# A change to a kernel

A Trainium2 kernel in raw Bass. Each change is traced through the code before it is run; then its result is given, and at the end why.

## The inputs

The reference program's inputs, by name, type and shape:

~~~text
x: float32 [6250, 64]
src: int32 [206250]
dst: int32 [206250]
edge_attr_48: float32 [206250, 48]
edge_type_3: int32 [206250]
L0_gnn_u: float32 [1, 16]
L0_gnn_W1: float32 [112, 256]
L0_gnn_b1: float32 [256]
L0_gnn_W2: float32 [256, 64]
L0_gnn_b2: float32 [64]
L1_gnn_W: float32 [128, 64]
L1_gnn_b: float32 [64]
L2_gnn_W_att: float32 [64, 512]
L2_gnn_att_src: float32 [8, 64]
L2_gnn_att_dst: float32 [8, 64]
L2_gnn_bias_att: float32 [64]
L2_gnn_W1: float32 [64, 128]
L2_gnn_b1: float32 [128]
L2_gnn_W2: float32 [128, 64]
L2_gnn_b2: float32 [64]
L2_gnn_ln1_g: float32 [64]
L2_gnn_ln1_b: float32 [64]
L2_gnn_ln2_g: float32 [64]
L2_gnn_ln2_b: float32 [64]
L3_gnn_W_rel: float32 [3, 64, 64]
L3_gnn_W_self: float32 [64, 64]
L3_gnn_b_self: float32 [64]
~~~

## The kernel

This version passes the check below. Parts that the changes do not touch are left out, as marked.

~~~python
import concourse.bass as bass
from concourse import mybir
from contextlib import ExitStack
f32, i32, bf16 = mybir.dt.float32, mybir.dt.int32, mybir.dt.bfloat16
ALU = mybir.AluOpType
ACT = mybir.ActivationFunctionType
X = mybir.AxisListType.X
P = 128
D = 64
FE = 48
HEADS = 8
HD = HEADS * D
HALF = 26
NACC = 4
JB = 7
BD = 16
GROUP = 4
QUAD = 8
# ... lines 19 to 29 left out
BN = 4
# ... lines 31 to 39 left out
class Chain:
    KINDS = ("c", "hw", "sw") + tuple(f"side{n}{t}" for n in range(4) for t in ("", "hw"))
    UNIT = {k: 1 if k == "c" or k[-1].isdigit() else 16 for k in KINDS}
    def __init__(self, nc, ctx, name, loops=0):
        self.nc, self.ctx, self.name = nc, ctx, name
# ... lines 45 to 47 left out
        self.sem = {k: self.ctx.enter_context(self.nc.semaphore(f"{self.name}_{k}")) for k in sorted(used)}
# ... lines 49 to 54 left out
    def add(self, engine, fn, kind="c", n=1, join=False):
# ... lines 56 to 59 left out
    def run(self, engine, eng):
        run_lanes([self], engine, eng)
    def emit(self, engine, eng, i):
        total, count = self.total(), dict.fromkeys(self.KINDS, 0)
        count["c"] = 1 if self.loops else 0
        before = "c"
        for n_step, (e, fn, kind, n, join) in enumerate(self.steps):
            if e == engine:
                if count[before]:
                    eng.wait_ge(self.sem[before], i * total[before] + count[before])
                elif n_step and self.prev:
# ... lines 71 to 108 left out
def build(nc, x, src, dst, edge_attr, edge_type, w0a, b0a, w0b, b0b, w1, b1, watt, att_s, att_d, batt, wf1, bf1, wf2,
# ... lines 110 to 124 left out
    KW = -(-KP // P)
# ... lines 126 to 133 left out
    HP = P // 2
# ... lines 135 to 161 left out
    with top:
        def sb(name, shape, dt=f32, ctx=top):
            return ctx.enter_context(nc.sbuf_tensor(name, shape, dt))
        def sem(name, into=None):
            if into is None:
                return top.enter_context(nc.semaphore(name))
            into.append(nc.alloc_semaphore(name))
            return into[-1]
# ... lines 170 to 173 left out
        ps = [banks[:, b, :] for b in range(8)]
# ... lines 175 to 189 left out
        run = [sb(f"run{h}", [P, HALF, D]) for h in range(2)]
        idx = [sb(f"idx{h}", [P, HALF], i32) for h in range(2)]
        row4_i = sb("quad_row", [P, J], i32)
        def bc(ap, shape):
            return ap.to_broadcast(shape)
        def normalise(ch, dst_t, src_t, tmp, relu=True, gain=None, shift=None):
# ... lines 196 to 200 left out
            ch.add(V, lambda e, i: e.tensor_tensor(dst_t[:, :, :], src_t[:, :, :], bc(s3, full), ALU.subtract))
# ... lines 202 to 277 left out
        def clear_floats(e, i):
# ... lines 279 to 282 left out
            return e.memset(run[1][:, :, :], 0.0)
# ... lines 284 to 358 left out
        before = sb("before", [P, 1], f32, nd)
# ... lines 360 to 432 left out
        def padding(e, i):
            e.scalar_tensor_tensor(pad4[0:HI, :], num4[0:HI, :], float(P), cnt4[0:HI, :], ALU.mult, ALU.subtract)
# ... lines 435 to 495 left out
        tail0.add(V, lambda e, i: e.scalar_tensor_tensor(skip4[:, :], k4[:, :], float(P), skip4[:, :], ALU.mult,
                                                         ALU.subtract))
# ... lines 498 to 503 left out
        with ExitStack() as ctx:
# ... lines 505 to 557 left out
            with nc.Block() as block:
                @block.sync
                def _(e):
                    def load(i, h, last=False):
# ... lines 562 to 569 left out
                        else:
                            e.dma_start(attr[h][:, :, :], attr_v[:, bass.ds(t0, HALF), :]).then_inc(s_attr[h], 16)
                    def load_rows(i, h):
                        hh = i * 2 + h
                        e.wait_ge(s_psrc, hh * NG + NG)
                        e.dma_start(srow[h][:, :], srct_d[bass.ds(hh * HALF * P, HS * P)].partition_broadcast(P))\
# ... lines 576 to 595 left out
                    tail0.run("sync", e)
                @block.tensor
                def _(e):
# ... lines 599 to 615 left out
                    with e.Fori(0, LOOPS) as i:
                        for h in range(2):
                            hh = i * 2 + h
                            e.wait_ge(s_stage, hh + 1)
                            def sums(k):
# ... lines 621 to 638 left out
                            for k in range(NG - 1):
                                sums(k)
# ... lines 641 to 644 left out
                            sums(NG - 1)
# ... lines 646 to 653 left out
                    tail0.run("tensor", e)
                @block.vector
                def _(e):
# ... lines 657 to 693 left out
                    def rest_one(hh, h):
                        e.wait_ge(s_high, 2 * hh + 1)
                        e.wait_ge(s_spread, hh * NZ + 1)
                        e.tensor_tensor(left0[0], pack[h][:, HS:HALF, :], high0[0], ALU.subtract).then_inc(s_left, 1)
                    def rest_two(hh, h):
                        e.wait_ge(s_high, 2 * hh + 2)
                        e.wait_ge(s_left, 2 * hh + 3)
                        e.tensor_tensor(left0[1], left0[0], high0[1], ALU.subtract).then_inc(s_left, 1)
# ... lines 702 to 714 left out
                    with e.Fori(0, LOOPS) as i:
                        for h in range(2):
# ... lines 717 to 738 left out
                            e.scalar_tensor_tensor(tgt[:, :], sfs[h][:, :], dumprow[:, 0:1], dups[h][:, :],
                                                   ALU.subtract, ALU.mult).then_inc(s_dup, 1)
# ... lines 741 to 750 left out
                    tail0.run("vector", e)
                @block.scalar
                def _(e):
# ... lines 754 to 764 left out
                    def negated(hh):
                        e.wait_ge(s_hot, hh * NG + 1)
                        for n, t in enumerate((dlo, dhi)):
                            last = e.activation(away[n][:, :], t[:, bass.ds(hh * HALF, HALF)], ACT.Copy, scale=-1.0)
                        last.then_inc(s_away, 1)
                    def hots(hh, h, k):
# ... lines 771 to 775 left out
                        for n, w in enumerate((P, HI)):
                            for r in range(a, b):
                                last = e.activation(gap[n][:, r - a, :], iota[:, 0:w], ACT.Square, bias=away[n][:, r:r + 1])
                        last.then_inc(s_gap, 1)
                        e.wait_ge(s_gap, hh * NG + k + 1)
                        e.activation(ohlo[h][:, a:b, :], gap[0][:, 0:b - a, :], ACT.Relu, bias=one[:, 0:1], scale=-1.0)
                        e.activation(ohhi[h][:, a:b, :], gap[1][:, 0:b - a, :], ACT.Relu, bias=one[:, 0:1], scale=-1.0)\
# ... lines 783 to 789 left out
                    def digits_of(hh, h):
                        e.wait_ge(s_spread, hh * NZ + 1)
                        e.copy(dig[1 - h][:, :, :], digs[:, bass.ds((hh + 1) * NZ * (ZA + 1), NZ * (ZA + 1))]
# ... lines 793 to 796 left out
                    with e.Fori(0, LOOPS) as i:
                        for h in range(2):
                            hh = i * 2 + h
                            e.wait_ge(s_tgt, hh + 2)
                            e.copy(sfs[1 - h][:, :], src0f[:, bass.ds((hh + 1) * HALF, HS)]).then_inc(s_stage, 1)
# ... lines 802 to 824 left out
                    tail0.run("scalar", e)
                @block.gpsimd
                def _(e):
# ... lines 828 to 831 left out
                    with e.Fori(0, LOOPS) as i:
                        for h in range(2):
# ... lines 834 to 836 left out
                            for r in range(HS):
# ... lines 838 to 840 left out
                                e.indirect_dma_start(acc_d[k], bass.IndirectOffsetOnAxis(ap=idx[h][:, r:r + 1], axis=0),
# ... lines 842 to 849 left out
        with ExitStack() as ctx:
# ... lines 851 to 867 left out
            (s_par, s_x, s_qx, s_vx, s_rx, s_b, s_z, s_ct, s_ctc, s_up, s_hid, s_down, s_y, s_qy, s_vy, s_ry, s_h,
# ... lines 869 to 872 left out
            wide = [P, JB, D]
            def span(c):
                return slice(c * JB, (c + 1) * JB)
            def per(t, n, c):
                return bc(t[:, n, span(c)].unsqueeze(2), wide)
            with nc.Block() as block:
# ... lines 879 to 893 left out
                def _(e):
                    for w in range(KW4):
                        for t, d in ((src_w4, srcp_d), (dst_w4, dstp_d)):
                            e.indirect_dma_start(t[:, w * P:(w + 1) * P], None, d.rearrange("(a b) -> a b", b=P),
                                                 bass.IndirectOffsetOnAxis(ap=first4_i[:, w:w + 1], axis=1))\
                             .then_inc(s_win4[w // 5], 16)
                @block.vector
                def _(e):
# ... lines 902 to 909 left out
                    def scale(s_r, s_v, n, c, to, s_to):
# ... lines 911 to 915 left out
                    def means(c):
                        e.wait_ge(s_agg[c], 16 * NACC)
                        n0 = 8 * c
                        a, cn, sc = agg[:, span(c), :], cntz[:, span(c)], st[:, span(c)]
                        for k in range(1, NACC):
                            if k > 1:
                                e.wait_ge(s_z, n0 + k - 1)
                            e.tensor_tensor(a, a, accs[k][:, span(c), :], ALU.add).then_inc(s_z, 1)
                        e.wait_ge(s_z, n0 + 3)
# ... lines 925 to 927 left out
                        e.wait_ge(s_z, n0 + 4)
                        e.tensor_scalar(sc, cn, 1.0, None, ALU.max).then_inc(s_z, 1)
                        e.wait_ge(s_z, n0 + 6)
                        e.reciprocal(sc, sc).then_inc(s_z, 1)
                        e.wait_ge(s_z, n0 + 7)
                        e.tensor_tensor(both[:, span(c), D:D + FE], agg[:, span(c), 0:FE],
                                        bc(sc.unsqueeze(2), [P, JB, FE]), ALU.mult).then_inc(s_z, 1)
                    def x_centre(c):
# ... lines 936 to 939 left out
                        e.tensor_tensor(xs[:, span(c), :], xs[:, span(c), :], bc(b0b_s[:, :].unsqueeze(1), wide), ALU.add)\
                         .then_inc(s_x, 1)
                    def y_centre(c):
                        e.wait_ge(s_down, c + 1)
                        e.wait_ge(s_x, 3 * c + 3)
                        e.tensor_tensor(xs[:, span(c), :], xs[:, span(c), :], tiles(ps[6 + c % 2], JB), ALU.add)\
                         .then_inc(s_y, 1)
                        e.wait_ge(s_y, 3 * c + 1)
                        e.wait_ge(s_b, c + 1)
                        centre(s_y, 1, c, 3 * c + 1)
# ... lines 950 to 952 left out
                    for t in range(NCH + 2):
# ... lines 954 to 962 left out
                        if t < NCH:
                            scale(s_rx, s_vx, 0, t, both[:, span(t), 0:D], s_b)
                        if t >= 2:
                            scale(s_ry, s_vy, 1, t - 2, hs[:, span(t - 2), :], s_h)
                @block.scalar
                def _(e):
# ... lines 969 to 973 left out
                    def root(s_v, n, c, s_to):
                        e.wait_ge(s_v, 2 * c + 2)
                        e.activation(var[:, n, span(c)], var[:, n, span(c)], ACT.Sqrt, bias=eps[:, 0:1], scale=1.0 / D)\
# ... lines 977 to 983 left out
                    def relu(c):
                        for k, (a, b) in enumerate(PARTS):
# ... lines 986 to 988 left out
                            for n in range(2):
                                last = e.activation(hid[:, n, a * P:b * P], ps[2 + 2 * k + n][:, 0:(b - a) * P], ACT.Relu,
                                                    bias=b0a_s[:, n:n + 1])
# ... lines 992 to 995 left out
                    for t in range(NCH + 2):
# ... lines 997 to 1000 left out
                        if t >= 2:
                            square(s_y, 3 * (t - 2) + 3, 1, t - 2, s_qy, s_vy)
# ... lines 1003 to 1009 left out
                def _(e):
                    e.wait_ge(s_par, 64)
                    for c in range(NCH):
# ... lines 1013 to 1029 left out
                        if c > 1:
                            e.wait_ge(s_y, 3 * (c - 2) + 1)
# ... lines 1032 to 1041 left out
        with ExitStack() as ctx:
# ... lines 1043 to 1065 left out
            sums = [sb(f"quad_running{k}", [P, BN, HP], f32, ctx) for k in range(2)]
            fold = sb("fold_parts", [P, D], f32, ctx)
            outs = [t[:, 0:BN, :].rearrange("p d f -> p (d f)") for t in run]
# ... lines 1069 to 1094 left out
            with nc.Block() as block:
                @block.sync
                def _(e):
# ... lines 1098 to 1104 left out
                    def turn(e, i, s):
                        if real(i, s, 2):
                            e.wait_ge(s_postc, 2 * i + s)
                            e.dma_start(quad_d[bass.ds((2 * i + s - 2) * HP, HP), :], outs[s][0:HP, :])\
# ... lines 1109 to 1113 left out
                def _(e):
                    e.iota(colf[:, :], [[1, HB]], base=0, channel_multiplier=0, allow_small_or_imprecise_dtypes=True)\
                     .then_inc(s_cols, 1)
                    def gather(i, s):
# ... lines 1118 to 1121 left out
                        for u in range(GP):
# ... lines 1123 to 1125 left out
                            e.indirect_dma_start(grow[s][:, u, :], None, h1_d,
                                                 bass.IndirectOffsetOnAxis(ap=gidx[s][:, u:u + 1], axis=0))\
# ... lines 1128 to 1132 left out
                def _(e):
                    e.memset(sums[1][:, :, HP - 1], 0.0).then_inc(s_scan, 1)
# ... lines 1135 to 1142 left out
                    def unpack(w):
                        k = slice(w * P, (w + 1) * P) if isinstance(w, int) else bass.ds(w * P, P)
                        b = slice(w, w + 1) if isinstance(w, int) else bass.ds(w, 1)
                        e.wait_ge(s_wt, w + 1)
                        e.tensor_scalar(w_node[:, :], dst_w4[:, k], base4[:, b], None, ALU.subtract).then_inc(s_unp, 1)
# ... lines 1148 to 1158 left out
                    def split():
                        e.wait_ge(s_ld, 32)
                        for n in range(3):
# ... lines 1162 to 1165 left out
                            if n < 2:
                                e.wait_ge(s_split, 2 * n + 1)
                                e.tensor_tensor(h1r[:, :, :], left[:, :, :], parts4[:, :, n * D:(n + 1) * D], ALU.subtract)\
# ... lines 1169 to 1178 left out
                    def scan(i, s):
# ... lines 1180 to 1183 left out
                        for d in range(BN):
                            e.tensor_tensor_scan(sums[s][:, d, :], keep[:, bass.ds((h - 2) * HP, HP)],
                                                 ps[4 + s][:, 0:BN * HP].rearrange("p (k d) -> p k d", d=BN)[:, :, d],
                                                 sums[1 - s][:, d, HP - 1:HP], ALU.mult, ALU.add).then_inc(s_scan, 1)
# ... lines 1188 to 1191 left out
                    def turn(e, i, s):
# ... lines 1193 to 1205 left out
                        elif real(i, s, 2):
# ... lines 1207 to 1221 left out
                def _(e):
# ... lines 1223 to 1226 left out
                    def codes(i, s, w):
# ... lines 1228 to 1230 left out
                        e.activation(negc[s][:, :, :], ps[7][:, 0:2 * P].rearrange("p (c k) -> p c k", c=2)
                                     [:, :, s * HP + HT - 4:s * HP + HT], ACT.Copy, scale=-1.0)
                        e.copy(code[s][:, :, :], ps[7][:, 0:2 * P].rearrange("p (c k) -> p c k", c=2)
                               [:, :, s * HP:s * HP + HT]).then_inc(s_code, 1)
                    def distances(i, s, n, lo, hi):
# ... lines 1236 to 1239 left out
                        for u in range(lo, hi):
                            last = e.activation(gapc[n][:, u, :], cols[:, 0:(P, HB)[n]], ACT.Square,
                                                bias=negc[s][:, n, u:u + 1])
                        if hi == 4:
                            last.then_inc(s_gapc, 1)
                    def last_hots(i, s, n):
                        h = 2 * i + s
                        e.wait_ge(s_gapc, 2 * h + n + 1)
                        last = e.activation((hlo, hcd)[n][HOTS][:, :, :], gapc[n][:, :, :], ACT.Relu, bias=unit[:, 0:1],
                                            scale=-1.0)
                        if n:
                            last.then_inc(s_ahot, 1)
                    def turn(e, i, s):
# ... lines 1253 to 1276 left out
                        elif real(i, s, 2):
# ... lines 1278 to 1293 left out
                def _(e):
# ... lines 1295 to 1341 left out
                    def post(i, s):
# ... lines 1343 to 1345 left out
                        for d in range(BN):
                            last = e.matmul(ps[6][0:HP, d * D:(d + 1) * D], sums[s][:, d, :], fold[:, :], start=True,
# ... lines 1348 to 1380 left out
        UD = 4
# ... lines 1382 to 1395 left out
        att_dst = sb("piece_att_dst", [P, KW * P], f32, maps)
        self_logit = sb("piece_self_logit", [P, KW * P], f32, maps)
        fresh = sb("piece_starts_block", [P, KW * P], f32, maps)
        pick = [sb(f"pick{r}", [P, P], bf16, maps) for r in range(GROUP)]
        identb = sb("ident_bf16", [P, P], bf16, maps)
        with ExitStack() as ctx:
# ... lines 1402 to 1416 left out
            spare = [t[:, :, :].rearrange("p r f -> p (r f)") for t in run]
# ... lines 1418 to 1453 left out
            wide = [P, JB, D]
            def span(c):
                return slice(c * JB, (c + 1) * JB)
            def per(t, c):
                return bc(t[:, span(c)].unsqueeze(2), wide)
            s_neigh = [sem(f"nodes1_rows{c}", used) for c in range(NCH)]
            (s_w, s_att, s_wlog, s_tr, s_ht, s_asd, s_pk, s_hx, s_const, s_thru, s_rows, s_cnt, s_idx,
             s_f, s_wt, s_out, s_es, s_lf, s_lt, s_lout, s_kl, s_kls, s_fresh, s_sel, s_sf, s_st, s_sc) = (
# ... lines 1462 to 1465 left out
                "last_piece_stored", "fresh", "picks", "src_f", "src_t", "src_out"))
# ... lines 1467 to 1478 left out
            with nc.Block() as block:
# ... lines 1480 to 1515 left out
                def _(e):
# ... lines 1517 to 1528 left out
                    for j in range(J):
                        e.indirect_dma_start(pair[:, j, D:2 * D], None, quad_d.rearrange("k (d f) -> (k d) f", f=D),
                                             bass.IndirectOffsetOnAxis(ap=row4_i[:, j:j + 1], axis=0))\
                         .then_inc(s_neigh[j // JB], 16)
                    e.wait_ge(s_idx, 1)
                    for w in range(KW):
                        e.indirect_dma_start(dst_w[:, w, :], None, dstp_d.rearrange("(a b) -> a b", b=P),
                                             bass.IndirectOffsetOnAxis(ap=start_i[:, w:w + 1], axis=1)).then_inc(s_win[w // 4], 16)
                    e.wait_ge(s_asd, 16)
                    for w in range(KW):
                        e.indirect_dma_start(log_w[:, w, :, :].rearrange("p d a -> p (d a)"), None,
                                             asd_d.rearrange("(b d) a -> b (d a)", d=BD),
                                             bass.IndirectOffsetOnAxis(ap=blk_i[:, w:w + 1], axis=0)).then_inc(s_lwin[w // 4], 16)
                @block.tensor
                def _(e):
# ... lines 1544 to 1608 left out
                    for w in range(KW):
# ... lines 1610 to 1612 left out
                        elif w == 0:
# ... lines 1614 to 1617 left out
                    for w in range(KW):
# ... lines 1619 to 1621 left out
                        elif w == 0:
# ... lines 1623 to 1628 left out
                def _(e):
# ... lines 1630 to 1654 left out
                    def root(c):
                        e.wait_ge(s_var, 2 * c + 1)
                        e.activation(var1[:, span(c)], var1[:, span(c)], ACT.Sqrt, bias=eps1[:, 0:1], scale=1.0 / D)\
# ... lines 1658 to 1690 left out
                    for w in range(KW):
# ... lines 1692 to 1694 left out
                        e.copy(att_dst[:, w * P:(w + 1) * P], ps[w % 2][:, 3 * P:4 * P]).then_inc(s_out, 1)
                    e.wait_ge(s_fresh, 2)
                    for w in range(KW):
                        e.wait_ge(s_lt, w + 1)
                        e.copy(att_dst[:, w * P:(w + 1) * P], ps[2 + w % 2][:, 0:P]).then_inc(s_lout, 1)
                        e.copy(self_logit[:, w * P:(w + 1) * P], ps[2 + w % 2][:, P:2 * P]).then_inc(s_lout, 1)
                @block.vector
                def _(e):
                    e.memset(eps1[:, :], LN_EPS).then_inc(s_eps, 1)
                    e.memset(ones[:, :], 1.0).then_inc(s_thru, 1)
                    e.memset(fresh[:, 0:1], 1.0).then_inc(s_fresh, 1)
# ... lines 1706 to 1717 left out
                    e.tensor_tensor(tile_f[:, :], kidx[:, :], blk[:, :], ALU.subtract).then_inc(s_cnt, 1)
# ... lines 1719 to 1772 left out
                    def centre(c):
# ... lines 1774 to 1777 left out
                        e.tensor_tensor(pre[:, :, :], tiles(ps[6 + c % 2], JB), bc(b1_s[:, :].unsqueeze(1), wide), ALU.add)\
# ... lines 1779 to 1787 left out
                    def scale(c):
# ... lines 1789 to 1795 left out
                    for t in range(NCH + 1):
                        if t < NCH:
                            means(t)
                        if t:
                            scale(t - 1)
# ... lines 1801 to 1812 left out
                    for n in range(SPLITS):
# ... lines 1814 to 1819 left out
                        if n < SPLITS - 1:
                            e.tensor_tensor(rest[:, :, :], left, part, ALU.subtract).then_inc(s_split, 1)
                    e.sem_inc(s_pk, 2)
                    for w in range(KW):
# ... lines 1824 to 1827 left out
                        e.tensor_scalar(node_i[w % 2][:, :], dst_w[:, w, :], blk16[:, w:w + 1], None, ALU.subtract)\
# ... lines 1829 to 1838 left out
                    e.tensor_tensor(fresh[:, 1:KW * P], att_dst[:, 1:KW * P], att_dst[:, 0:KW * P - 1], ALU.not_equal)\
                     .then_inc(s_fresh, 1)
                    e.wait_ge(s_fresh, 2)
                    e.tensor_scalar(fresh[:, :], fresh[:, :], -BIG, None, ALU.mult).then_inc(s_fresh, 1)
# ... lines 1843 to 1854 left out
        with ExitStack() as ctx:
            gathered = sb("tile_rows", [P, TRING, QUAD, ROW], f32, ctx)
            kept = [sb(f"kept_l2_{u}", [P, QUAD, KEPT], f32, ctx) for u in range(RING)]
            tags = [sb(f"tags_l2_{u}", [P, QUAD, 32], bf16, ctx) for u in range(2)]
            tagt = [sb(f"tags_t_l2_{u}", [P, HALFQ, P], bf16, ctx) for u in range(2)]
            lin = [sb(f"edge_logit_{u}", [P, QUAD, P], f32, ctx) for u in range(2)]
            spare = [t[:, :, :].rearrange("p r f -> p (r f)") for t in run]
            exp = [t[:, 0:QUAD * P].rearrange("p (r a) -> p r a", a=P) for t in spare]
            prob = [sb(f"prob_{u}", [P, QUAD, P], f32, ctx) for u in range(2)]
            fade = [sb(f"fade_{u}", [P, QUAD], f32, ctx) for u in range(2)]
# ... lines 1865 to 1878 stand in the diff
                return ps[5 + r // GROUP][:, r % GROUP * W1:(r % GROUP + 1) * W1]
            def at(i, u, lag):
                return i + (u + lag) // RING, (u + lag) % RING
            def real(i, u):
                return not isinstance(i, int) or 0 <= i * RING + u < NQ
            def sweep(e, turn, after):
                for u in range(RING):
                    turn(0, u)
# ... lines 1887 to 1899 left out
            with nc.Block() as block:
                @block.gpsimd
                def _(e):
                    def gather(t, to, k):
                        e.indirect_dma_start(to, None, hx_d, bass.IndirectOffsetOnAxis(ap=src_col[:, t:t + 1], axis=0))\
# ... lines 1905 to 1912 left out
                            e.sem_inc(s_pace, 1)
                        if g >= TSEMS:
                            e.wait_ge(s_tile[g % TSEMS], 16 * QUAD * (g // TSEMS) + 16)
                            e.sem_inc(s_pace, 1)
                        for r in range(QUAD):
                            gather(min(g * QUAD + r, T - 1), gathered[:, g % TRING, r, :], g % TSEMS)
                @block.scalar
                def _(e):
# ... lines 1921 to 1926 stand in the diff
                    def logit_tags(i, u):
                        j = i * RING + u
                        cols = places_act[0]
                        e.wait_ge(s_there, j + 1)
                        e.wait_ge(s_tag, j + 1)
                        for r in range(QUAD):
                            last = e.copy(tags[u % 2][:, r, 0:SPLITS * HEADS],
                                          flat[:, D + 1:][:, bass.ds(cols[r], ROW - D - 1)].bitcast(bf16))
                        last.then_inc(s_as, 1)
                    def tags_out(i, u):
                        j = i * RING + u
                        e.wait_ge(s_tag, j + 3)
# ... lines 1939 to 1954 stand in the diff
                        e.wait_ge(s_turn, j + 3)
                        e.wait_ge(s_sum, j + SUMS0 - 1)
                        e.copy(prob[u % 2][:, :, :], t8).then_inc(s_prob, 1)
                    def turn(i, u):
                        if real(i, u):
                            tags_out(i, u)
                        if real(*at(i, u, -2)):
                            prob_out(*at(i, u, -2))
# ... lines 1963 to 1969 stand in the diff
                            logit_tags(*at(i, u, 2))
                    for u in range(2):
                        load_places(0, u)
                        logit_tags(0, u)
                    sweep(e, turn, 2)
                @block.tensor
                def _(e):
                    e.sem_inc(s_tag, 2)
                    e.sem_inc(s_y, 2)
# ... lines 1979 to 1983 left out
                        e.wait_ge(s_as, j + 1)
                        e.wait_ge(s_tagc, j + 1)
                        for h in range(HALFQ):
                            last = e.transpose(ps[0].bitcast(bf16)[:, h * P:(h + 1) * P],
                                               tags[u % 2][:, h * GROUP:(h + 1) * GROUP, :].rearrange("p r c -> p (r c)"),
                                               identb[:, :])
                        last.then_inc(s_tag, 1)
# ... lines 1991 to 1997 stand in the diff
                                                start=True, stop=True)
                        last.then_inc(s_y, 1)
                    def places(i, u):
                        j = i * RING + u
                        return loaded(place[0:1, bass.ds(j * QUAD, QUAD)], mybir.EngineType.PE, 0, LIMIT)
                    def sums(i, u, cols):
                        j = i * RING + u
                        e.wait_ge(s_prob, j + 2)
                        for h in range(HALFQ):
                            e.wait_ge(s_half if h == 0 else s_run, j + 2)
                            for r in range(h * GROUP, (h + 1) * GROUP):
                                last = e.matmul(summed(r), prob[u % 2][:, r, :], flat[:, bass.ds(cols[r], W1)], start=True, stop=True)
                            last.then_inc(s_first if h == 0 else s_sum, 1)
                    def turn_exps(i, u):
                        j = i * RING + u
                        e.wait_ge(s_exp, j + 3)
                        e.wait_ge(s_prob, j + 1)
                        for r in range(QUAD):
                            last = e.transpose(ps[3 + r // GROUP][:, r % GROUP * P:(r % GROUP + 1) * P],
                                               exp[u % 2][:, r, :], ident[:, :])
                        last.then_inc(s_turn, 1)
                    def turn(i, u):
# ... lines 2020 to 2024 left out
                        if real(*at(i, u, -2)):
                            sums(*at(i, u, -2), cols)
# ... lines 2027 to 2031 left out
                def _(e):
                    e.sem_inc(s_small, SMALL)
                    e.memset(best[:, 0:1], 0.0).then_inc(s_wrap, 1)
                    e.sem_inc(s_half, 2)
                    e.memset(kept[RING - 1][:, QUAD - 1, :], 0.0).then_inc(s_run, 2)
                    def node_tags(i, u):
                        j = i * RING + u
                        e.wait_ge(s_tag, j + 1)
                        e.tensor_tensor(tags[u % 2][:, :, SPLITS * HEADS:32].rearrange("p r (d c) -> p r d c", c=4),
                                        bc(slot_node[:, bass.ds(j * QUAD, QUAD), :].unsqueeze(3), [P, QUAD, 2, 4]),
                                        bc(iota[:, 0:4].unsqueeze(1).unsqueeze(1), [P, QUAD, 2, 4]), ALU.not_equal)\
                         .then_inc(s_neq, 1)
                    def small(i, u, n):
                        j = i * RING + u
# ... lines 2046 to 2081 stand in the diff
                    def maxima(i, u):
                        e.wait_ge(s_kept[u], i * 16 + 16)
                        e.tensor_copy(kept[u][:, :, W1], best[:, 1 + u * QUAD:1 + (u + 1) * QUAD])
                    def step(i, u, r):
                        j = i * RING + u
                        earlier = kept[u][:, r - 1, 0:W1] if r else kept[(u - 1) % RING][:, QUAD - 1, 0:W1]
                        if r == 0:
                            e.wait_ge(s_exp, j + 3)
                            e.wait_ge(s_first, j + 1)
                            e.wait_ge(s_run, j + 2)
                            e.sem_inc(s_begun, 1)
                            e.sem_clear(s_step)
                        elif r == GROUP:
                            e.wait_ge(s_sum, j + SUMS0 + 1)
                            e.wait_ge(s_half, j + 3)
                        else:
                            e.wait_ge(s_step, r - r // GROUP)
                        done = {GROUP - 1: s_half, QUAD - 1: s_run}.get(r, s_step)
                        e.scalar_tensor_tensor(kept[u][:, r, 0:W1], earlier, fade[u % 2][:, r:r + 1], summed(r), ALU.mult,
                                               ALU.add).then_inc(done, 1)
                    def turn(i, u):
                        now, old = real(i, u), real(*at(i, u, -3))
                        def steps(*which):
                            if old:
                                for r in which:
                                    step(*at(i, u, -3), r)
# ... lines 2108 to 2115 stand in the diff
                            small(i, u, 2)
                            small(i, u, 3)
                        if real(*at(i, u, 2)):
                            node_tags(*at(i, u, 2))
                        if now:
                            small(i, u, 4)
                            small(i, u, 5)
                    for u in range(2):
# ... lines 2124 to 2130 left out
                def _(e):
# ... lines 2132 to 2141 left out
                    def store(i, u):
                        j = i * RING + u
                        e.wait_ge(s_run, j + 3)
                        e.dma_start(piece_d[bass.ds(j * QUAD, QUAD), :, :].rearrange("k p f -> p k f"),
# ... lines 2146 to 2148 left out
                    with e.Fori(0, ROUNDS - 1) as i:
                        needs = loaded(need[:, bass.ds(i * RING + AHEAD, RING)], mybir.EngineType.SP, 1, TU)
# ... lines 2151 to 2163 left out
        with ExitStack() as ctx:
# ... lines 2165 to 2175 left out
            (s_diff, s_exp, s_den, s_w, s_self, s_mul, s_add, s_t, s_tc, s_proj, s_out, s_store, s_typ, s_par) = (
                sem(f"l2t_{n}") for n in ("max_step", "exp", "denominator", "weight", "self_message", "scaled", "added",
# ... lines 2178 to 2181 left out
            with nc.Block() as block:
# ... lines 2183 to 2200 left out
                def _(e):
                    for v in range(NU):
                        if v >= GR:
                            e.wait_ge(s_mul, v - GR + 1)
                        e.indirect_dma_start(got[v % GR][0:BP, :, :].rearrange("p a f -> p (a f)"), None, rows_d,
                                             bass.IndirectOffsetOnAxis(ap=at_i[0:BP, v:v + 1], axis=0))\
                         .then_inc(s_got[v % GR], 16)
                @block.vector
                def _(e):
                    def step_down(v):
                        g, q = UNITS[v]
                        n0 = g * BD + q * UD
                        e.wait_ge(s_got[v % GR], 16 * (v // GR + 1))
                        e.tensor_tensor(selfe[v % 2][0:BP, :],
                                        own_e[0:BP, n0:n0 + UD, :].rearrange("p d a -> p (d a)"),
                                        got[v % GR][0:BP, :, D + 1], ALU.subtract).then_inc(s_diff, 1)
                    def weights(v):
                        e.wait_ge(s_exp, v + 1)
# ... lines 2219 to 2228 left out
                    def messages(v):
                        g, q = UNITS[v]
                        n0 = g * BD + q * UD
# ... lines 2232 to 2236 left out
                        h4 = own_h[0:BP, n0:n0 + UD, :].unsqueeze(2)
# ... lines 2238 to 2260 left out
                def _(e):
                    def exp(v):
                        e.wait_ge(s_diff, v + 1)
                        e.activation(selfe[v % 2][0:BP, :], selfe[v % 2][0:BP, :], ACT.Exp).then_inc(s_exp, 1)
                    exp(0)
                    exp(1)
                    for v, (g, q) in enumerate(UNITS):
# ... lines 2268 to 2272 left out
                        if v + 2 < NU:
                            exp(v + 2)
                        e.wait_ge(s_proj, v + 1)
                        n0 = g * BD + q * UD
                        e.copy(attn[0:BP, n0:n0 + UD, :], ps[4 + v % 2][0:BP, 0:UD * D].rearrange("p (d f) -> p d f", f=D))\
# ... lines 2278 to 2304 left out
        with ExitStack() as ctx:
# ... lines 2306 to 2329 left out
            wide = [P, JB, D]
            def span(c):
                return slice(c * JB, (c + 1) * JB)
            def row(t):
                return bc(t[:, :].unsqueeze(1), wide)
            def per(t, n, c):
                return bc(t[:, n, span(c)].unsqueeze(2), wide)
            with nc.Block() as block:
# ... lines 2338 to 2449 left out
                def _(e):
# ... lines 2451 to 2455 left out
                    def root(s_from, k, n, c, s_to):
                        e.wait_ge(s_from, k)
                        e.activation(var[:, n, span(c)], var[:, n, span(c)], ACT.Sqrt, bias=eps[:, 0:1], scale=1.0 / D)\
# ... lines 2459 to 2465 left out
                    def relu(c):
                        for k, (a, b) in enumerate(PARTS):
# ... lines 2468 to 2470 left out
                            e.activation(hid[:, a * P:b * P], ps[2 + k][:, 0:(b - a) * P], ACT.Relu, bias=bf1_s[:, 0:1])\
# ... lines 2472 to 2569 left out
        with ExitStack() as ctx:
# ... lines 2571 to 2574 left out
            SLOTS = HALF + 1
# ... lines 2576 to 2583 left out
            keep, sums = (sb(n, [P, D, SLOTS], f32, ctx) for n in ("same_by_feature", "sums_by_feature"))
# ... lines 2585 to 2634 left out
            with nc.Block() as block:
                @block.scalar
                def _(e):
                    def stage_index(hh, h):
                        e.copy(idx[h][:, :], src_i[:, bass.ds(hh * HALF, HALF)]).then_inc(s_idx, 1)
                    def body(i, h, more):
# ... lines 2641 to 2644 left out
                        e.copy(turned[:, :, 0], sums[:, :, HALF])
                        e.copy(turned[:, :, 1:SLOTS], g[h][:, :, :].rearrange("p r f -> p f r"))
                        e.copy(keep[:, :, 1:SLOTS], bc(same[:, bass.ds(hh * HALF, HALF)].unsqueeze(1), [P, D, HALF]))\
# ... lines 2648 to 2653 left out
                        e.copy(run[h][:, :, :], sums[:, :, 1:SLOTS].rearrange("p f r -> p r f")).then_inc(s_back, 1)
# ... lines 2655 to 2663 left out
                def _(e):
                    with e.Fori(0, LP) as i:
                        for h in range(2):
# ... lines 2667 to 2669 left out
                            for r in range(NGA):
                                e.indirect_dma_start(g[h][:, r, :], None, y3_d,
                                                     bass.IndirectOffsetOnAxis(ap=idx[h][:, r:r + 1], axis=0))\
                                 .then_inc(s_rows[h], 16)
                @block.sync
                def _(e):
# ... lines 2676 to 2683 left out
                    def load(i, h):
                        e.dma_start(rowb[h][:, :], srct_d[bass.ds(count(i, h) * ND * P, ND * P)].partition_broadcast(P))\
                         .then_inc(s_code_row[h], 16)
                    def store(i, h):
                        e.wait_ge(s_back, count(i, h) + 2)
                        e.dma_start(per_edge(run_d)[:, bass.ds(count(i, h) * HALF, HALF), :], run[h][:, :, :])\
# ... lines 2690 to 2710 left out
                def _(e):
                    e.memset(sums[:, :, HALF:SLOTS], 0.0)
# ... lines 2713 to 2749 left out
                    def split():
                        for n in range(NPART):
# ... lines 2752 to 2754 left out
                            if n < NPART - 1:
                                e.wait_ge(s_parts, 2 * n + 1)
                                flat = hs[:, :, :].rearrange("p j f -> p (j f)")
                                e.tensor_tensor(flat, flat, parts3[:, n, :], ALU.subtract).then_inc(s_parts, 1)
# ... lines 2759 to 2777 left out
                    def select(i, h, m):
# ... lines 2779 to 2782 left out
                        e.tensor_tensor(prod[b][:, :, :], ps[4 + b][:, 0:WJ].rearrange("p (j f) -> p j f", f=D),
                                        bc(mask_j[:, bass.ds(t * JB, JB)].unsqueeze(2), [P, JB, D]), ALU.mult)\
# ... lines 2785 to 2794 left out
                    def relation(i, h, k):
# ... lines 2796 to 2800 left out
                        e.tensor_tensor(prod_r[:, 0:w, :, :],
                                        ps[7][:, 0:w * WR].rearrange("p (m r f) -> p m r f", r=3, f=D),
                                        bc(mask_r[:, bass.ds((count(i, h) * ND + lo) * 3, w * 3)]
# ... lines 2804 to 2810 left out
                    def scan(i, h):
# ... lines 2812 to 2814 left out
                        e.tensor_tensor_scan(sums[:, :, :].rearrange("p f r -> p (f r)"),
# ... lines 2816 to 2913 left out
        with ExitStack() as ctx:
            res = sb("rel_sum", [P, J, D], f32, ctx)
            NCH = J // JB
            wide = [P, JB, D]
# ... lines 2918 to 2922 left out
            with nc.Block() as block:
                @block.gpsimd
                def _(e):
                    for j in range(J):
                        e.indirect_dma_start(res[:, j, :], None, run_d,
                                             bass.IndirectOffsetOnAxis(ap=last_i[:, j:j + 1], axis=0))\
                         .then_inc(s_row[j // JB], 16)
                @block.tensor
                def _(e):
                    for c in range(NCH):
                        for j in range(JB):
                            last = e.matmul(ps[c][:, j * D:(j + 1) * D], link[:, c * JB + j, :], run[1][:, HALF - 1, :],
# ... lines 2935 to 2937 left out
                def _(e):
                    for c in range(NCH):
                        part3 = res[:, span(c), :]
                        e.wait_ge(s_row[c], 16 * JB)
                        e.tensor_tensor(part3, part3, bc(nonempty[:, span(c)].unsqueeze(2), wide), ALU.mult)\
# ... lines 2943 to 2994 left out
~~~

## The check

Each version is built for the chip and then run in the instruction-level simulator with its race detector on. The run must end, and the outputs must be finite and agree with the reference within bounds. A version can fail by a data race, a semaphore race, a deadlock, NaN or inf, wrong values, a read of memory that it has not written, or a refusal by the build. The simulator fills memory that was never written with NaN and refuses most reads of bytes that still belong to an earlier tile.

## Change 1, to the kernel above

~~~diff
--- before.py
+++ after.py
@@ -1865,14 +1865,14 @@
             top8 = [sb(f"piece_max_{u}", [P, QUAD], f32, ctx) for u in range(2)]
             best = sb("running_max", [P, 1 + RING * QUAD], f32, ctx)
             drop = [sb(f"max_step_{u}", [P, QUAD], f32, ctx) for u in range(2)]
+            less = [sb(f"minus_max_{u}", [P, QUAD], f32, ctx) for u in range(2)]
             s_kept = [sem(f"l2_kept_stored{u}") for u in range(RING)]
             s_tile = [sem(f"l2_tiles{k}") for k in range(TSEMS)]
             (s_there, s_pace, s_pace_sp, s_neq, s_as, s_tag, s_tagc, s_y, s_small, s_wrap, s_exp, s_turn, s_prob, s_sum, s_first, s_half,
-             s_begun, s_step, s_run, s_slope) = (sem(f"l2_{n}") for n in (
+             s_begun, s_step, s_run, s_lin) = (sem(f"l2_{n}") for n in (
                 "tiles_there", "pace", "pace_of_signals", "node_tags", "logit_tags", "tags_t", "tags_copied", "logits", "small", "wrapped", "exps",
-                "exps_t", "prob", "sums", "first_sums", "half_run", "run_begun", "run_step", "run", "slope"))
-            SMALL = 9
-            new8 = ps[7][:, 0:QUAD]
+                "exps_t", "prob", "sums", "first_sums", "half_run", "run_begun", "run_step", "run", "logits_with_dst"))
+            SMALL = 7
             y8 = banks[:, 1:3, :].rearrange("p b (r a) -> p (b r) a", a=P)
             t8 = banks[:, 3:5, :].rearrange("p b (r a) -> p (b r) a", a=P)
             def summed(r):
@@ -1921,6 +1921,7 @@
                     e.sem_inc(s_exp, 2)
                     e.sem_inc(s_prob, 1)
                     e.sem_inc(s_tagc, 1)
+                    e.sem_inc(s_lin, 1)
                     places_act = [None]
                     def load_places(i, u):
                         places_act[0] = loaded(place[0:1, bass.ds((i * RING + u) * QUAD, QUAD)], mybir.EngineType.Activation, 0, LIMIT)
@@ -1939,16 +1940,20 @@
                         e.wait_ge(s_y, j + 1)
                         e.copy(tagt[u % 2][:, :, :],
                                ps[0].bitcast(bf16)[:, 0:HALFQ * P].rearrange("p (h a) -> p h a", a=P)).then_inc(s_tagc, 1)
-                    def slope(i, u):
+                    def dst_half(i, u):
                         j = i * RING + u
-                        e.wait_ge(s_small, j * SMALL + SMALL + 1)
-                        e.activation(lin[u % 2][:, :, :], y8, ACT.Copy, scale=0.2).then_inc(s_slope, 1)
+                        e.wait_ge(s_y, j + 3)
+                        for r in range(QUAD):
+                            last = e.activation(lin[u % 2][:, r, :], y8[:, r, :], ACT.Identity,
+                                                bias=att_dst[:, bass.ds(j * QUAD + r, 1)])
+                        last.then_inc(s_lin, 1)
                     def exps(i, u):
                         j = i * RING + u
                         e.wait_ge(s_small, j * SMALL + 2 * SMALL)
                         e.wait_ge(s_turn, j + 1)
                         e.wait_ge(s_run, j + 1)
-                        e.activation(exp[u % 2][:, :, :], lin[u % 2][:, :, :], ACT.Exp)
+                        for r in range(QUAD):
+                            e.activation(exp[u % 2][:, r, :], lin[u % 2][:, r, :], ACT.Exp, bias=less[u % 2][:, r:r + 1])
                         e.activation(fade[u % 2][:, :], drop[u % 2][:, :], ACT.Exp).then_inc(s_exp, 1)
                     def prob_out(i, u):
                         j = i * RING + u
@@ -1963,7 +1968,7 @@
                         if real(*at(i, u, 2)):
                             load_places(*at(i, u, 2))
                         if real(i, u):
-                            slope(i, u)
+                            dst_half(i, u)
                         if real(*at(i, u, -1)):
                             exps(*at(i, u, -1))
                         if real(*at(i, u, 2)):
@@ -1991,7 +1996,7 @@
                     def spread(i, u):
                         j = i * RING + u
                         e.wait_ge(s_tagc, j + 2)
-                        e.wait_ge(s_small, j * SMALL + 2)
+                        e.wait_ge(s_lin, j + 1)
                         for h in range(HALFQ):
                             for r in range(GROUP):
                                 last = e.matmul(ps[1 + h][:, r * P:(r + 1) * P], pick[r][:, :], tagt[u % 2][:, h, :],
@@ -2046,36 +2051,28 @@
                         k8 = bass.ds(j * QUAD, QUAD)
                         new, old = best[:, 1 + u * QUAD:1 + (u + 1) * QUAD], best[:, u * QUAD:(u + 1) * QUAD]
                         z, t, d = lin[u % 2], top8[u % 2], drop[u % 2]
-                        wide = [P, QUAD, P]
                         n0 = j * SMALL + SMALL
-                        if n == 0:
-                            e.wait_ge(s_y, j + 3)
-                            e.tensor_tensor(y8, y8, bc(att_dst[:, k8].unsqueeze(2), wide), ALU.add)\
-                             .then_inc(s_small, 1)
-                        elif n == 1:
-                            e.wait_ge(s_slope, j + 1)
-                            e.tensor_tensor(z[:, :, :], z[:, :, :], y8, ALU.max)\
-                             .then_inc(s_small, 1)
+                        if n == 1:
+                            e.wait_ge(s_lin, j + 2)
+                            e.scalar_tensor_tensor(z[:, :, :], z[:, :, :], 0.2, z[:, :, :], ALU.mult, ALU.max).then_inc(s_small, 1)
                         elif n == 2:
-                            e.wait_ge(s_small, n0 + 2)
+                            e.wait_ge(s_small, n0 + 1)
                             e.tensor_reduce(t[:, :], z[:, :, :], X, ALU.max).then_inc(s_small, 1)
                         elif n == 3:
-                            e.wait_ge(s_small, n0 + 3)
+                            e.wait_ge(s_small, n0 + 2)
                             e.tensor_tensor(t[:, :], t[:, :], self_logit[:, k8], ALU.max).then_inc(s_small, 1)
                         elif n == 4:
-                            e.wait_ge(s_small, n0 + 4)
+                            e.wait_ge(s_small, n0 + 3)
                             if u == 0:
                                 e.wait_ge(s_wrap, i + 1)
                             e.tensor_tensor_scan(new, fresh[:, k8], t[:, :], best[:, u * QUAD:u * QUAD + 1],
                                                  ALU.add, ALU.max).then_inc(s_small, 1)
                         else:
+                            e.tensor_tensor(d[:, :], old, fresh[:, k8], ALU.add).then_inc(s_small, 1)
+                            e.wait_ge(s_small, n0 + 4)
+                            e.wait_ge(s_exp, j + 1)
+                            e.tensor_scalar(less[u % 2][:, :], new, -1.0, None, ALU.mult).then_inc(s_small, 1)
                             e.wait_ge(s_small, n0 + 5)
-                            e.tensor_copy(new8, new).then_inc(s_small, 1)
-                            e.tensor_tensor(d[:, :], old, fresh[:, k8], ALU.add).then_inc(s_small, 1)
-                            e.wait_ge(s_small, n0 + 6)
-                            e.tensor_tensor(z[:, :, :], z[:, :, :], bc(new8.unsqueeze(2), wide), ALU.subtract)\
-                             .then_inc(s_small, 1)
-                            e.wait_ge(s_small, n0 + 7)
                             e.tensor_tensor(d[:, :], d[:, :], new, ALU.subtract).then_inc(s_small, 1)
                             if u == RING - 1:
                                 e.tensor_copy(best[:, 0:1], best[:, RING * QUAD:RING * QUAD + 1]).then_inc(s_wrap, 1)
@@ -2108,8 +2105,6 @@
                         if old:
                             maxima(*at(i, u, -3))
                         steps(0, 1, 2, 3)
-                        if now:
-                            small(i, u, 0)
                         steps(4, 5, 6, 7)
                         if now:
                             small(i, u, 1)
~~~

### Trace

**Step 1. The hunks.**
- Allocation: adds `less`, two `[P, QUAD]` f32 SBUF tiles of 32 bytes per partition. Replaces `s_slope` with `s_lin`, sets `SMALL` from 9 to 7, and drops `new8` (bank 7).
- Scalar preamble: `e.sem_inc(s_lin, 1)`.
- Scalar body: `slope` becomes `dst_half`, eight ACTIVATEs from `y8` (banks 1 and 2) to `lin[u % 2]` with a column of `att_dst` as bias. `exps` becomes eight ACTIVATEs with a column of `less` as bias.
- Scalar turn: calls `dst_half` where `slope` stood.
- Tensor `spread`: waits on `s_lin` instead of `s_small`.
- Vector `small`: case 0 is gone. Case 1 works in place on `lin`. The waits of cases 2 to 4 are renumbered. Case 5 is rewritten over `drop`, `best` and `less`.
- Vector turn: the call `small(i, u, 0)` is removed.

**Step 2. Does SMALL = 7 match the increments?**
Cases 1, 2, 3 and 4 give one each. Case 5 gives three: the add into `d`, the write of `less`, and the subtract. The total is 7. `e.sem_inc(s_small, SMALL)` seeds 7.
For j = 0, n0 = 7 and the values run from 8 to 14. `exps` waits for `j * SMALL + 2 * SMALL` = 14. For j = 1 they run from 15 to 21, and the wait is 21. For a middle j = 10, n0 = 77 and the last value is 84, the wait of `exps`. The last quad follows the same formula, so the count is sound.

**Step 3. `s_lin` and banks 1 and 2.**
`spread(j)` waits `s_lin >= j + 1`. With the seed of 1, j = 0 goes at once. j = 1 needs 2, which is `dst_half(0)` complete; j = 10 needs 11, which is `dst_half(9)`. `dst_half(j)` waits `s_y >= j + 3`, where the seed is 2 and `spread` adds 1, so it starts after `spread(j)`.
The vector's reads and writes of `y8` are all removed. ScalarE's last ACTIVATE carries the increment, and the Trainium skill's page on PSUM calls the ScalarE queue strict FIFO. TensorE writing and ScalarE reading therefore alternate, with no bank collision here.

**Step 4. Can `dst_half(j)` overwrite `lin` too early?**
`lin[u % 2]` was last used for j - 2, by vector cases 1 and 2 and by `exps(j - 2)`. In scalar turn j, `prob_out(j - 2)` stands before `dst_half(j)` and waits `s_turn >= j + 1`.
`turn_exps(j - 2)` waits `s_exp >= j + 1`. With the seed of 2, that is `exps` 0 to j - 2 complete. `exps(j - 2)` itself waited for all seven vector increments of j - 2. For j = 2, this means `s_exp >= 3`, hence `exps(0)` done. The seed of `s_turn` is not among the printed lines, but `prob_out` would be reading the transposed result of `exps(j - 2)`, so the printed wait is read that way. For j = 0 and 1 there is no earlier user of `lin` in this phase.

**Step 5. Are the new operands legal, and who writes them?**
The `bias` operands are `[P, 1]` f32 columns in SBUF, a per-partition pointer as ScalarE takes it. `att_dst[:, bass.ds(j * QUAD + r, 1)]` was already read as `att_dst[:, k8]` over the same columns; its writers are the earlier `e.copy(att_dst...)`.
`lin` is written whole by the eight ACTIVATEs: r from 0 to 7, 128 columns each. `y8[:, r, :]` lies in bank 1 for r = 0 to 3 and in bank 2 for r = 4 to 7. Case 1 waits `s_lin >= j + 2`, that is, `dst_half(j)`. Its in-place max(0.2z, z) is the leaky slope. `less` is written before `exps` passes its wait of step 2, and exp(z - max) is the former value.

**Step 6. Reuse of `less` and `drop`.**
`less` at j is written after `e.wait_ge(s_exp, j + 1)`, so `exps(j - 2)` has finished reading. At j = 0 and 1 the seed of 2 lets it through.
The add into `drop` stands before that wait. Is its reader `exps(j - 2)` done? Case 1 of the same turn waited for `dst_half(j)`, which by step 4 follows `exps(j - 2)`. This overwrite is ordered.

**Step 7. Case 4 followed by case 5.**
The vector turn runs `small(i, u, 4)` and then `small(i, u, 5)`. The queue is now:
- wait `s_small >= n0 + 3`, and `s_wrap` if u is 0;
- `tensor_tensor_scan(new, ...)`, which increments to n0 + 4;
- `e.tensor_tensor(d[:, :], old, fresh[:, k8], ALU.add)`;
- only then `e.wait_ge(s_small, n0 + 4)`.

Do `old` and `new` share bytes? `new` is `best[:, 1 + u * QUAD:1 + (u + 1) * QUAD]`, and `old` is `best[:, u * QUAD:(u + 1) * QUAD]`. For u = 0 the scan writes columns 1 to 8, and the add reads columns 0 to 7. Columns 1 to 7 are common. For u = 1 the scan writes 9 to 16 and the add reads 8 to 15, with 9 to 15 common. Every u has seven such columns.

Does anything else order them? Case 5 opens with the add; its first wait is the next line. Before the change, `e.wait_ge(s_small, n0 + 5)` stood ahead of both `new8` and the add, and n0 + 5 was the scan's own increment. The new wait for the scan, n0 + 4, has been placed one instruction too late.

Does queue order do? The Trainium skill's VectorE page says the pipeline drain does not make a same-engine read-after-write safe: with no semaphore between two consecutive DVE ops, the tail of the just-written tile was read stale. An intervening DVE op also removed the effect there, but here none stands between. The overlap is left unordered on the first quad and on every later one.

**Step 8. The rest of case 5.**
`less` reads `new` after n0 + 4, which is the scan. The subtract waits n0 + 5, which is the add; it reads `d` and `new`. The write of `best[:, 0:1]` at u = RING - 1 follows these waits. Only the add is exposed.

**Step 9. Deadlock and the removed waits.**
Removing case 0 takes its wait on `s_y`, which `dst_half` now carries. In turn j the chain is `tags_out(j)`, `spread(j)` (needing `dst_half(j - 1)`), `dst_half(j)`, vector case 1. Case 5 needs `exps(j - 2)`, which scalar turn j - 1 has issued. `exps(j - 1)` needs vector turn j - 1 and, through `s_run`, the steps of j - 3, which stand ahead of case 1 in vector turn j. No cycle appears in the printed lines.

**Step 10. Forecast.**
The one fault found is step 7: the scan's write of `best` and the following add's read of seven of the same columns have no wait between them. It is met on the first quad and on any schedule. The race detector should report it before any numerical comparison; stale maxima would be a later consequence. Counts, PSUM handover, buffer reuse and operands close. A data race is expected.

Verdict before the run: it fails with a data race (chance of passing: 4 in 100).

### Result

The version failed with a data race.

~~~text
RaceCondition: Single-core race (core 0)
READ(running_max) without proper synchronization with prior op WRITE(running_max) which is DVE instruction #9497, but this READ is only synchronized with DVE instructions through #9495.
Prior Instruction I-18206 : DVE TensorScalarPtr wait:S[l2_wrapped]>=1 out=[dt.float32@running_max_set+1:[[49, 128], [1, 8]]] in=[dt.float32@piece_starts_block_set:[[2048, 128], [1, 8]], dt.float32@running_max_set:[[49, 128], [1, 1]], dt.float32@piece_max_0_set:[[8, 128], [1, 8]]] op0=AluOpType.add reverse0=False op1=AluOpType.max reverse1=False apply_transpose=False is_tensor_scalar_addr=False is_scalar_tensor_tensor=True is_tensor_tensor_scan=True negate_second_output=False  update:S[l2_small]++1
Current Instruction I-18207 : DVE TensorTensor out=[dt.float32@max_step_0_set:[[8, 128], [1, 8]]] in=[dt.float32@running_max_set:[[49, 128], [1, 8]], dt.float32@piece_starts_block_set:[[2048, 128], [1, 8]]] op=AluOpType.add  update:S[l2_small]++1
~~~

## Trying a fix

Step 7 found this fault. The message's prior I-18206 is the scan writing `running_max` columns 1 to 8. The current I-18207 is the add reading columns 0 to 7 unsynchronised. The wait on `n0 + 4` must precede that add.

~~~diff
--- before.py
+++ after.py
@@ -2069,6 +2069,6 @@
                                                  ALU.add, ALU.max).then_inc(s_small, 1)
                         else:
+                            e.wait_ge(s_small, n0 + 4)
                             e.tensor_tensor(d[:, :], old, fresh[:, k8], ALU.add).then_inc(s_small, 1)
-                            e.wait_ge(s_small, n0 + 4)
                             e.wait_ge(s_exp, j + 1)
                             e.tensor_scalar(less[u % 2][:, :], new, -1.0, None, ALU.mult).then_inc(s_small, 1)
~~~

The scan's own increment brings `s_small` to `n0 + 4`, so the add now reads finished columns, and `less` still reads `new` behind the same wait. No increment moves: the add still gives `n0 + 5`, the write of `less` `n0 + 6` and the subtract `n0 + 7`. The swap adds no cyclic wait, since the scan stands ahead of it. The remaining risk is a fault elsewhere in the change that the early stop hid, such as a buffer reuse. Chance of passing: 90 in 100.

The patched version passed the check.

The pass confirms that the scan and the add are now ordered, and no second fault showed behind them; the patched version was not run on a chip. The patch cures the fault: the wait that stood one line late now precedes the read, and no wait is added. It gives up only the overlap of the add with the scan, which was the fault itself. All of change 1's other lines stay.

## Why change 1 failed

In the passing kernel `e.wait_ge(s_small, n0 + 5)`, then the scan's count, stood ahead of the add and protected it. The rule comes from the message and the VectorE page: queue order does not make a same-engine read-after-write safe. That page measured stale reads between consecutive DVE operations with no semaphore, so a chip can meet this fault; this scan and add were not run there.

The trace in hindsight. Step 7 decided it, by listing the scan, the add and then the n0 + 4 wait, and by counting the shared columns. Step 4 rested on a reading of `s_turn`, whose seed is left out. The patched version keeps `e.wait_ge(s_exp, j + 1)` after the add, so its pass agrees with step 6, where `dst_half(j)` orders the reuse of `drop`. It also supports steps 2, 3 and 9: the count of 7, the handover of banks 1 and 2, and the absence of a deadlock.

To carry over. When instructions between two VectorE operations are removed or reordered, check that a wait that covers the first one's completion still stands before the first reader of its output, shifted slices of the same tile included; the engine's own order does not replace that wait.
